# A change to a kernel

A Trainium2 kernel in raw Bass. Each change is traced through the code before it is run; then its result is given, and at the end why.

## The inputs

From the reference program:

~~~python
kernel_name = 'mk_xattn_ffn_d1_seqx_r8_42ee46'
~~~

The reference program's inputs, by name, type and shape:

~~~text
x: float32 [16, 100, 256]
ctx_2048: float32 [16, 1444, 256]
L0_xattn_Wq: float32 [256, 256]
L0_xattn_bq: float32 [256]
L0_xattn_Wkv: float32 [256, 512]
L0_xattn_bkv: float32 [512]
L0_xattn_Wp: float32 [256, 256]
L0_xattn_bp: float32 [256]
L0_ffn_Wr: float32 [256, 8]
L0_ffn_br: float32 [8]
L0_ffn_W1: float32 [256, 1024]
L0_ffn_b1: float32 [1024]
L0_ffn_W2: float32 [1024, 256]
L0_ffn_b2: float32 [256]
L0_ffn_A1: float32 [8, 16, 256]
L0_ffn_B1: float32 [8, 1024, 16]
L0_ffn_A2: float32 [8, 16, 1024]
L0_ffn_B2: float32 [8, 256, 16]
~~~

## The kernel

This version passes the check below. Parts that the changes do not touch are left out, as marked.

~~~python
from contextlib import ExitStack
import concourse.bass as bass
import numpy as np
from concourse import mybir
F32 = mybir.dt.float32
BF16 = mybir.dt.bfloat16
F16 = mybir.dt.float16
ALU = mybir.AluOpType
ACT = mybir.ActivationFunctionType
AX = mybir.AxisListType
RMAX = bass.bass_isa.ReduceOp.max
ds = bass.ds
P = 128
BATCH, SEQ, D = 16, 100, 256
H, HD = 16, 16
NQ = BATCH * SEQ
NK = 16 * 1444
E, R, FF = 8, 16, 1024
DC = D // P
# ... lines 20 to 27 left out
QT_TILES = 13
NQP = QT_TILES * P
XTILES = 16
TPS = 4
STEP = TPS * P
Q_STEPS = XTILES // TPS
K_STEPS = NK // STEP
STEPS = Q_STEPS + K_STEPS + 1
RING = 3
LOOP_AT = Q_STEPS + 1
# ... lines 38 to 46 stand in the diff
BTILES = GROUPS * GT
TILES = BODY_C * BTILES + 1
LASTK = NK - P
DUP = BODY_C * BTILES * P - LASTK
# ... lines 51 to 68 stand in the diff
QROWS = ((0, 0), (16, 1), (32, 2), (48, 0), (64, 1), (80, 0))
NROW = 6 * HD
MROW = NROW + 3
SROWS = (0, 16, 32, 64, 80, 96)
# ... lines 73 to 94 stand in the diff
R_STEPS = 8 + 2 * 9 + 1
class Step:
    def __init__(self, first, i=None):
        self.first, self.i = first, i
        self.n = first if i is None else first + RING * i
        self.r = first % RING
    def uses(self, since):
        u = (self.first - since) // RING + 1
        return u if self.i is None else u + self.i
    def __add__(self, k):
        return Step(self.first + k, self.i)
# ... lines 106 to 113 left out
def has(k, first=0):
    return k.i is not None or first <= k.first < STEPS
def build(nc, x, ctx, Wq, bq, Wkv, bkv, Wp, bp, Wr, br, W1, b1, W2, b2, A1, B1, A2, B2, out):
    stack = ExitStack()
    with stack:
        def sem(name):
            return stack.enter_context(nc.semaphore(name))
        def dram(name, shape, dt):
            return nc.dram_tensor(name, shape, dt, kind="Internal").ap()
        def tensors(st):
# ... lines 124 to 130 stand in the diff
        vx_d = dram("v_int_last", (H, P, HD), F16)
        x_rows, ctx_rows = x.rearrange("b s d -> (b s) d"), ctx.rearrange("b s d -> (b s) d")
        psum = stack.enter_context(nc.psum_tensor("psum", [P, 8, 512], F32))
        sb = tensors(stack)
        identf = sb("identf", [P, P], F32)
        identb = sb("identb", [P, P], BF16)
        ones = sb("ones", [P, HD + 1], F32)
        ones_x = sb("ones_x", [P, HD + 1], F32)
        sel = sb("sel", [P, HD + 1], F32)
# ... lines 140 to 149 left out
        with ExitStack() as st:
# ... lines 151 to 157 left out
            part = [sb(f"part{i}", [P, RING, DC, STEP], BF16) for i in range(3)]
# ... lines 159 to 168 left out
            qintT = sb("qintT", [P, DC, NQP], BF16)
            qstep = sb("qstep", [P, H, XTILES], F32)
        with ExitStack() as st:
            sb = tensors(st)
            K3 = sb("K3", [P, BODY_C * REGION], BF16)
            KX = sb("KX", [P, 2, P], BF16)
            QT = sb("QT", [P, 3, NQ], BF16)
# ... lines 176 to 182 stand in the diff
            m3 = sb("m3", [P, 3, PT + 1], BF16)
            mT = sb("mT", [3 * (PT + 1), P], BF16)
            vwin = sb("vwin", [P, VPARTS, VCH, HD], F16)
            vxw = sb("vxw", [P, HD], F16)
            acc_s = sb("acc_s", [P, QB], F32)
            rsum = sb("rsum", [SEQ, BLOCKS], F32)
            with ExitStack() as st2:
# ... lines 190 to 197 left out
                wp = sb("wp", [P, DC, D], F32)
                bp_r = sb("bp_r", [SEQ, D], F32)
                wr = sb("wr", [P, DC, E], F32)
                br_r = sb("br_r", [SEQ, E], F32)
                w1 = sb("w1", [P, DC, FF], F32)
                w2 = sb("w2", [P, FC, D], F32)
                b1c = sb("b1c", [P, FC], F32)
# ... lines 205 to 211 stand in the diff
        with ExitStack() as st:
            sb = tensors(st)
            x1 = sb("x1", [SEQ, BATCH, D], F32)
            st2n = sb("st2n", [SEQ, 3, BATCH], F32)
            hT = sb("hT", [P, DC, NQ], F32)
            lg = sb("lg", [SEQ, 4, BATCH, E], F32)
            lgs = sb("lgs", [SEQ, 2, BATCH], F32)
            iota_e = sb("iota_e", [SEQ, E], F32)
# ... lines 220 to 239 left out
        pool_passed, sp_passed, pe_passed = sem("pool_passed"), sem("sp_passed"), sem("pe_passed")
# ... lines 241 to 248 left out
        k_turned, part0, rest0, part1, part2 = sem("k_turned"), sem("part0"), sem("rest0"), sem("part1"), sem("part2")
        v_step_max, v_max = sem("v_step_max"), sem("v_max")
        k_stored = [sem(f"k_stored{r}") for r in range(RING)]
# ... lines 252 to 258 stand in the diff
        k1_in, k1x_in = [sem(f"k1_in{r}") for r in range(3)], [sem(f"k1x_in{j}") for j in range(2)]
        qs_in, ql_in, qx_in, kx_in, mx_in = sem("qs_in"), sem("ql_in"), sem("qx_in"), sem("kx_in"), sem("mx_in")
        qs_split = sem("qs_split")
        k_in = [sem(f"k_in{r}") for r in range(3)]
        q_in, m_in = sem("q_in"), sem("m_in")
# ... lines 264 to 266 left out
        s1_ready, s1_free = sem("s1_ready"), sem("s1_free")
        m_step, m3_ready, mt_copied = sem("m_step"), sem("m3_ready"), sem("mt_copied")
        s2_ready, exp_done = sem("s2_ready"), sem("exp_done")
# ... lines 270 to 290 left out
            return psum[:, 2 + j, :]
        ct_psum, kt_psum = psum[:, 0:2, :], psum[:, 6:8, :]
        def qi_psum(c):
# ... lines 294 to 301 stand in the diff
        def block_of(h, b):
            return BLOCKS * h + b
        def groups_before(h, b, c):
            return BODY_C * GROUPS * block_of(h, b) + GROUPS * c
        def tiles_before(h, b, c):
            return TILES * block_of(h, b) + 1 + BTILES * c
        def body_of(h, b, c):
            return BODIES * h + BODY_C * b + c
        def s1_at(h, b, c):
            return PRO_SLOTS + SLOTS_BLOCK * block_of(h, b) + SLOT_AT[c]
# ... lines 312 to 323 left out
        def pool_after(pool):
            with pool.Fori(0, BLOCKS) as b:
                for i in range(ITEMS):
                    f, e, _ = item(i)
                    pool.wait_ge(c_made, AR + ITEMS * b + i + 1)
                    if e == 0:
                        if i < 2:
                            pool.wait_ge(block_done, b)
                        pool.sem_inc(pool_passed, 1)
# ... lines 333 to 337 left out
        def act_after(act):
            act.wait_ge(w_turned, 1)
            act.activation(a1T[:], psum[:, 0, 0:D].rearrange("p (c n) -> p c n", c=DC), ACT.Copy).then_inc(w_ready, 1)
# ... lines 341 to 372 left out
        def dve_after(dve):
# ... lines 374 to 390 left out
            for b in range(BLOCKS):
                dve.wait_ge(o_proj, b + 1)
                at = 2 * (b % 2)
# ... lines 394 to 450 left out
            with dve.Fori(0, BLOCKS) as b:
                dve.wait_ge(combT_ready, 1)
                dve.tensor_copy(combS[:], combT[:, ds(b * QB, QB)]).then_inc(combS_ready, 1)
# ... lines 454 to 457 left out
                for i in range(ITEMS):
                    f, e, _ = item(i)
# ... lines 460 to 469 left out
                dve.tensor_tensor(res[:], psum[0:SEQ, 6:8, :].rearrange("p a (s n) -> p (a s) n", n=D),
                                  x1[:, ds(BLOCKS * b, BLOCKS), :], ALU.add).then_inc(block_done, 1)
        def pe_after(pe):
            pe.wait_ge(loads_done, 1)
            pe.wait_ge(fw_in, FW)
            pe.wait_ge(s1_free, 2 + S1_END + 2)
# ... lines 476 to 530 left out
            pe.sem_inc(c_made, AR)
            pe.sem_inc(mixed, CR)
            pe.sem_inc(t2_done_c, CR // BATCH_I)
            def t2_batch(b, k):
# ... lines 535 to 537 left out
                for f2 in range(2):
                    for g in range(4):
                        i = BATCH_I * k + 2 * g + f2
                        f, e, _ = item(i)
# ... lines 542 to 544 left out
            with pe.Fori(0, BLOCKS) as b:
# ... lines 546 to 575 left out
                for s in range(BLOCKS):
                    at = psum[0:SEQ, 6 + s // 2, s % 2 * D:(s % 2 + 1) * D]
# ... lines 578 to 586 left out
        def _(sp):
# ... lines 588 to 591 left out
            for b in range(BLOCKS):
                rows = x_rows[QB * b:QB * (b + 1), :]
                sp.dma_start(xn[:, PT * b:PT * (b + 1), :], rows[0:MAIN, :].rearrange("(t p) d -> p t d", p=P)).then_inc(x_in, 16)
# ... lines 595 to 606 left out
            def store_v(k):
                if not has(k, Q_STEPS):
                    return
                sp.wait_ge(biased, TPS * (k.n + 1))
                if k.i is None and k.first == STEPS - 1:
                    sp.dma_start(vx32_d[:, :], kv[:, k.r, TPS - 1, D:2 * D]).then_inc(v_stored[k.r], 16)
# ... lines 613 to 615 left out
            def store_k(k):
                if not has(k):
                    return
                for i, made in enumerate((part0, part1, part2)):
                    sp.wait_ge(made, k.n + 1)
                    sp.sem_inc(sp_passed, 1)
                    new = 0
                    if k.i is None and k.first < Q_STEPS:
                        dst = qT_d[i, :, k.first * STEP:(k.first + 1) * STEP]
                    elif k.i is None and k.first == STEPS - 1:
                        new = STEP - NK % STEP
                        dst = kT_d[i, :, NK - STEP + new:NK]
                    else:
                        dst = kT_d[i, :, ds(key_row(k), STEP)]
                    sp.dma_start(dst.rearrange("(c p) n -> p c n", p=P), part[i][:, k.r, :, new:STEP])\
                        .then_inc(k_stored[k.r], 16)
            def slot(k):
                load(k + RING)
                store_v(k)
# ... lines 635 to 643 stand in the diff
                at, size = REGIONS[r]
                for row, i in KROWS:
                    sp.dma_start(K3[row:row + HD, at:at + size],
                                 kT_d[i, ds(head * HD, HD), at:at + size]).then_inc(k_in[r], 16)
            def load_kx(head, parity):
                for row, i in KROWS:
                    sp.dma_start(KX[row:row + HD, parity, :], kT_d[i, ds(head * HD, HD), LASTK:NK]).then_inc(kx_in, 16)
            def load_q(head, ring):
                for row, i in QROWS:
                    queries = QT[row:row + HD, ring, :].rearrange("d (b r) -> d b r", b=BLOCKS)
                    rows = qT_d[i, ds(head * HD, HD), :]
                    sp.dma_start(queries[:, :, 0:MAIN], rows[:, 0:BLOCKS * MAIN].rearrange("d (b r) -> d b r", b=BLOCKS))\
                        .then_inc(q_in, 16)
                    sp.dma_start(queries[:, :, MAIN:QB], rows[:, BLOCKS * MAIN:NQ].rearrange("d (b r) -> d b r", b=BLOCKS))\
# ... lines 658 to 686 stand in the diff
                             vo[:, c % 2, :, :, :].rearrange("p h t d -> p h (t d)")).then_inc(vo_stored[c % 2], 16)
# ... lines 688 to 723 stand in the diff
            sp.dma_start(vx_d.rearrange("h p d -> p h d"), vox[:]).then_inc(vx_stored, 16)
            after_job(4 * CHUNKS - 1)
# ... lines 726 to 732 stand in the diff
            sp.wait_ge(vo_stored[0], 16 * 5)
            sp.wait_ge(vo_stored[1], 16 * 4)
            sp.wait_ge(vx_stored, 16)
# ... lines 736 to 738 left out
            for r in range(1, BODY_C):
# ... lines 740 to 742 left out
            def load_ffn(part):
                if part == 0:
                    sp.dma_start(wp[:], Wp.rearrange("(c p) n -> p c n", p=P)).then_inc(fw_in, 16)
                    sp.dma_start(bp_r[:], bp.partition_broadcast(SEQ)).then_inc(fw_in, 16)
                    sp.dma_start(wr[:], Wr.rearrange("(c p) n -> p c n", p=P)).then_inc(fw_in, 16)
                    sp.dma_start(br_r[:], br.partition_broadcast(SEQ)).then_inc(fw_in, 16)
# ... lines 749 to 764 left out
            def block(h, b, last, turn=-1):
                for c in range(BODY_C):
                    at = s1_at(h, b, c)
                    body = BODY_C * b + c
                    end = turn == BLOCKS - 1 and c == BODY_C - 1
                    nxt = 0 if end else body + 1
                    ahead = 1 if end and not last else 0
                    head = (h + (2 if end else 1)) % H
                    for q in range(VPARTS):
                        if q < 2:
                            after_job(at + EXTRAS[q])
                            sp.sem_inc(sp_passed, 1)
                            load_k1x(head, 2 * nxt + q, q)
                        if q == 1 and end:
                            load_qs(QX, (h + 2) % H, BLOCKS * MAIN, qx_in)
                        if q == 1 and c == BODY_C - 1:
# ... lines 781 to 807 stand in the diff
                        following = h + 1 if turn == BLOCKS - 1 and not last else h
                        sp.dma_start(vxw[:], vx_d[ds(following, 1), :, :].rearrange("a p n -> (a p) n")).then_inc(vxw_in, 16)
                        if turn == 2 and not last:
                            load_kx(h + 1, (h + 1) % 2)
                    if turn == BLOCKS - 1 and not last:
                        load_region(h + 1, c)
            with sp.Fori(0, H - 1) as h:
                sp.wait_ge(q_in, 192 * (h + 2))
                sp.sem_inc(sp_passed, 1)
# ... lines 817 to 819 left out
                for b in range(2, BLOCKS):
                    block(h, b, False, b)
            with sp.Fori(0, 2) as b:
# ... lines 823 to 835 stand in the diff
            for q in range(VPARTS):
                sp.wait_ge(v_in[q], 16 * (BODIES * H + 1))
            sp.wait_ge(vxw_in, 16 * (BLOCKS * H + 1))
            sp.sem_inc(loads_done, 1)
            sp.wait_ge(s1_free, 2 + S1_END + 2)
            sp.dma_start(x1[:], x.rearrange("b s d -> s b d")).then_inc(x1_in, 16)
            with sp.Fori(0, BLOCKS) as b:
                sp.wait_ge(block_done, b + 1)
                sp.dma_start(out.rearrange("b s d -> s b d")[:, ds(BLOCKS * b, BLOCKS), :], res[:]).then_inc(out_stored, 16)
            sp.wait_ge(out_stored, 16 * BLOCKS)
        @block.gpsimd
        def _(pool):
            pool.memset(identf[:], 0.0).then_inc(zeroed, 1)
            pool.memset(identb[:], 0.0).then_inc(zeroed, 1)
            pool.memset(sel[:], 0.0).then_inc(zeroed, 1)
            for w in (ones, ones_x):
                pool.memset(w[:, 0:HD], 0.0).then_inc(zeroed, 1)
                pool.memset(w[:, HD:HD + 1], INT_STEP).then_inc(zeroed, 1)
# ... lines 854 to 860 left out
            for g in range(4):
                pool.affine_select(out=sel[:], in_=sel[:], compare_op=ALU.not_equal, fill=1.0,
                                   base=-32 * g, pattern=[[-1, HD + 1]], channel_multiplier=1).then_inc(zeroed, 1)
                pool.wait_ge(zeroed, 10 + g)
            pool.memset(ones_x[0:DUP, :], 0.0).then_inc(ident_ready, 1)
            def slot(k):
                if has(k):
# ... lines 868 to 870 left out
                    view = kv[:, k.r, :, 0:D].rearrange("p t (h d) -> p t h d", h=H)
# ... lines 872 to 878 left out
                    if k.i is None and k.first < Q_STEPS:
                        pool.wait_ge(qi_kept, k.first + 1)
# ... lines 881 to 884 left out
                if has(j):
                    pool.wait_ge(part1, j.n + 1)
                    if j.i is not None or j.first >= RING:
                        pool.wait_ge(k_stored[j.r], 48 * (j.uses(j.r) - 1))
                    pool.tensor_tensor(part[2][:, j.r, :, :], rest[:, j.r, :, :], part[1][:, j.r, :, :], ALU.subtract)\
# ... lines 890 to 892 left out
            pool.partition_all_reduce(vabs[:], vmax[:], P, RMAX).then_inc(v_absmax, 1)
            pool.wait_ge(k_turned, STEPS)
# ... lines 895 to 902 stand in the diff
            pool.wait_ge(vx_round, 1)
            pool.memset(vox[0:DUP, :, :], 0.0).then_inc(vx_zero, 1)
# ... lines 905 to 919 left out
            pool.sem_inc(f_const, 1)
# ... lines 921 to 924 left out
            pool.wait_ge(vo_stored[0], 16 * 5)
            pool.wait_ge(vo_stored[1], 16 * 4)
# ... lines 927 to 930 left out
            def body(h, b, c):
                if c == 0:
                    pool.wait_ge(exp_done, S2_RING + tiles_before(h, b, 0))
                    pool.wait_ge(pv_done_x, block_of(h, b))
                    pool.sem_inc(pool_passed, 1)
                    pool.tensor_scalar(xhx[:], yx[:], INT_STEP, 0.0, ALU.mult, ALU.add).then_inc(rounded_yx, 1)
                for g in range(GROUPS):
                    pool.wait_ge(exp_done, S2_RING + tiles_before(h, b, c) + GT * (g + 1))
                    pool.wait_ge(pv_done, groups_before(h, b, c) + g + 1)
                    pool.sem_inc(pool_passed, 1)
# ... lines 941 to 945 left out
        def _(act):
# ... lines 947 to 949 left out
            act.mul(wq[:], wq[:], HD ** -0.5).then_inc(wq_scaled, 1)
            act.mul(bq_r[:], bq_r[:], HD ** -0.5).then_inc(wq_scaled, 1)
            def slot(k):
                j = k + 1
                if has(j):
                    act.wait_ge(src_turned, j.n + 1)
                    if j.i is not None or j.first >= RING:
                        act.wait_ge(projected, TPS * (j.n - RING + 1))
                    act.activation(srcT[:, j.r, :, :], ct_psum, ACT.Copy).then_inc(src_copied, 1)
                j = k + -1
                if has(j):
# ... lines 961 to 964 left out
                    act.activation(part[0][:, j.r, :, :], kt_psum, ACT.Copy).then_inc(part0, 1)
                    act.wait_ge(rest0, j.n + 1)
                    act.activation(part[1][:, j.r, :, :], rest[:, j.r, :, :], ACT.Copy).then_inc(part1, 1)
            prep_slots(act, slot)
            act.wait_ge(qi_turned, 1)
            for c in range(DC):
                act.activation(qintT[:, c, :], qi_psum(c)[:, 0:NQP], ACT.Copy).then_inc(qi_copied, 1)
            def mt_copy(turn, head, at, n, buf):
                act.wait_ge(s1_ready, at + n + 2)
                act.wait_ge(m_in, 48 * turn)
                act.wait_ge(mx_in, 48 * head)
                act.activation(mT[:], buf[0:3 * (PT + 1), 0, :].bitcast(BF16)[:, 0:P], ACT.Copy)\
                    .then_inc(mt_copied, 1)
                act.wait_ge(mt_copied, turn + 1)
                act.sem_inc(s1_free, 2)
            mt_copy(0, 0, 0, 4 * CHUNKS, s1_buf(4 * CHUNKS))
            act.wait_ge(vx_stored, 16)
            act.wait_ge(vo_stored[0], 16 * 5)
            act.wait_ge(vo_stored[1], 16 * 4)
# ... lines 984 to 987 left out
            def body(h, b, c):
                if c == 0:
                    act.wait_ge(s2_ready, tiles_before(h, b, 0))
                    act.wait_ge(summed_x, block_of(h, b))
                    act.wait_ge(rounded_yx, block_of(h, b))
                    act.activation(yx[:], s2_bank(S2_RING - 1), ACT.Exp).then_inc(exp_done, 1)
                for s in range(GROUPS):
                    if c == 0 and s == LAG_PV:
                        act.wait_ge(summed, YR + groups_before(h, b, 0))
                        act.wait_ge(pv_done, YR + groups_before(h, b, 0))
                        act.wait_ge(rsum_done, block_of(h, b))
                        act.activation(acc_s[:], ACC, ACT.Copy).then_inc(evicted, 1)
# ... lines 1000 to 1008 stand in the diff
            act.wait_ge(summed, YR + groups_before(H, 0, 0))
            act.wait_ge(pv_done, YR + groups_before(H, 0, 0))
            act.wait_ge(rsum_done, BLOCKS * H)
            act.activation(acc_s[:], ACC, ACT.Copy).then_inc(evicted, 1)
            act_after(act)
        @block.vector
        def _(dve):
# ... lines 1016 to 1037 left out
            def slot(k):
                if has(k):
# ... lines 1040 to 1046 left out
                    for j in range(TPS):
                        dve.wait_ge(projected, TPS * k.n + j + 1)
                        dve.tensor_tensor(kv[:, k.r, j, 0:width], kv_psum(j)[:, 0:width], bias[:], ALU.add)\
                            .then_inc(biased, 1)
                    dve.wait_ge(biased, TPS * (k.n + 1))
# ... lines 1052 to 1088 left out
            dve.tensor_copy(steps[:, :, :, 0:PT], qstep[:, :, 0:PT * BLOCKS].rearrange("p h (b t) -> p h b t", b=BLOCKS))\
                .then_inc(qs_split, 1)
            dve.tensor_copy(steps[:, :, :, PT], qstep[:, :, QT_TILES - 1:QT_TILES].to_broadcast([P, H, BLOCKS]))\
                .then_inc(qs_split, 1)
# ... lines 1093 to 1099 left out
            def job(t, column, at, n, buf):
                dve.wait_ge(s1_ready, at + n + 1)
                dve.tensor_reduce(mpart[:, t, column], buf[:, :, 0:CHALF], AX.XY, ALU.max).then_inc(s1_free, 1)
            def maxima(turn, place, at):
                dve.wait_ge(s1_free, 2 + at)
                steps = 6 * turn
                dve.tensor_reduce(mx[:, 0, :], mpart[:], AX.X, ALU.max).then_inc(m_step, 1)
                dve.wait_ge(m_step, steps + 1)
                dve.tensor_tensor(mx[:, 2, :], mx[:, 0, :],
                                  qstep4[:, ds(place, 1), :].rearrange("p a t -> p (a t)"), ALU.mult).then_inc(m_step, 1)
                dve.wait_ge(m_step, steps + 2)
                dve.tensor_scalar(mx[:, 1, :], mx[:, 2, :], float(np.log(PMAX)), None, ALU.add).then_inc(m_step, 1)
                dve.wait_ge(m_step, steps + 3)
                dve.wait_ge(mt_copied, turn)
                dve.tensor_copy(m3[:, 0, :], mx[:, 1, :]).then_inc(m_step, 1)
                dve.wait_ge(m_step, steps + 4)
                dve.tensor_tensor(mx[:, 2, :], mx[:, 1, :], m3[:, 0, :], ALU.subtract).then_inc(m_step, 1)
                dve.wait_ge(m_step, steps + 5)
                dve.tensor_copy(m3[:, 1, :], mx[:, 2, :]).then_inc(m_step, 1)
                dve.wait_ge(m_step, steps + 6)
                dve.tensor_tensor(m3[:, 2, :], mx[:, 2, :], m3[:, 1, :], ALU.subtract).then_inc(m3_ready, 1)
            def round_values(c):
                dve.wait_ge(vin_scaled, c + 1)
# ... lines 1123 to 1129 stand in the diff
                for t in range(PT + 1):
                    n = (PT + 1) * chunk + t
                    job(t, slice(chunk, chunk + 1), 0, n, s1_buf(n))
                if chunk in ROUND_AT:
                    round_values(ROUND_AT.index(chunk))
            dve.wait_ge(vx_scaled, 1)
            dve.tensor_scalar(vox[:].rearrange("p h d -> p (h d)"), vinx[:], RNE, -RNE, ALU.add, ALU.add)\
                .then_inc(vx_round, 1)
            maxima(0, 0, 4 * CHUNKS)
            for n in range(4 * CHUNKS + 2, PRO_SLOTS):
                i = n - 4 * CHUNKS - 2
# ... lines 1141 to 1147 stand in the diff
                                  rsum[:].unsqueeze(2).to_broadcast([SEQ, BLOCKS, HD]), ALU.mult).then_inc(s1_free, 2)
            def body(h, b, c):
# ... lines 1150 to 1164 stand in the diff
                        outputs(block_of(h, b), at, n)
                        n += 2
            dve.wait_ge(ring_init, 2)
# ... lines 1168 to 1171 left out
        def _(pe):
# ... lines 1173 to 1177 left out
            def slot(k):
# ... lines 1179 to 1190 left out
                if has(k):
# ... lines 1192 to 1194 left out
                    for t in range(TPS):
                        if k.i is not None or k.first >= 1:
                            pe.wait_ge(biased, TPS * (k.n - 1) + t + 1)
# ... lines 1198 to 1214 left out
            pe.wait_ge(biased, TPS * STEPS)
# ... lines 1216 to 1220 left out
            def job(tile, keys, at, n, buf):
                pe.wait_ge(s1_free, at + n + 1)
                for k in range(2):
                    top, end = HALVES[k]
                    last = pe.matmul(buf[:, k, 0:CHALF], tile[top:end, :], keys[top:end, :], start=True, stop=True)
                last.then_inc(s1_ready, 1)
            def tile_of(t, lead):
                if t == PT:
                    return QX[:]
# ... lines 1230 to 1236 stand in the diff
            pe.wait_ge(src_copied, STEPS)
            pe.wait_ge(biased, TPS * STEPS)
            pe.wait_ge(rest0, STEPS)
            pe.sem_inc(s1_free, 2)
            pe.sem_inc(exp_done, S2_RING)
# ... lines 1242 to 1261 stand in the diff
            def turn_out(B, at, n):
# ... lines 1263 to 1269 stand in the diff
                for j in range(GT):
                    last = pe.matmul(ACC[32 * j:32 * j + HD + 1, :], ones[:], y[:, g % YR, j, :],
                                     start=(start and j > 0), stop=True, skip_group_check=True)
                last.then_inc(summed, 1)
            def value_group(before, g):
                if g >= 0 and g % 5 == 0:
                    pe.wait_ge(v_in[g // 5], 16 * (before + 1))
                pe.wait_ge(rounded_y, YR + g + 1 + GROUPS * before)
                for j in range(GT):
                    last = pe.matmul(ACC[32 * j:32 * j + HD, :], vwin[:, g % GROUPS // 5, GT * (g % 5) + j, :],
# ... lines 1280 to 1282 left out
            def body(h, b, c):
                at = s1_at(h, b, c)
                B = block_of(h, b)
                T = tiles_before(h, b, c)
                queries = QT[0:MROW, h % 3, ds(b * QB, QB)]
                pe.wait_ge(k_in[c], 96 * (h + 1))
                if c == 0:
                    pe.wait_ge(m_in, 48 * (B + 1))
                done = extra = 0
# ... lines 1292 to 1298 stand in the diff
                    nonlocal done
                    for _ in range(count):
# ... lines 1301 to 1336 stand in the diff
                        pe.wait_ge(evicted, block_of(h, b) + 1)
                        pe.wait_ge(exp_done, S2_RING + T)
                        pe.matmul(ACC[0:HD + 1, :], ones_x[:], yx[:], start=True, stop=True, skip_group_check=True)\
# ... lines 1340 to 1344 left out
                    if c == 0 and g == 1:
                        pe.wait_ge(vxw_in, 16 * (block_of(h, b) + 1))
                        pe.wait_ge(rounded_yx, block_of(h, b) + 1)
# ... lines 1348 to 1352 left out
                    if c == 0 and s == EPI_SLOT:
                        turn_out(block_of(h, b), at, done)
                        extra = 2
            def head_start(h):
# ... lines 1357 to 1359 left out
                pe.sem_inc(pe_passed, 1)
            bodies(pe, body, head_start)
            pe.wait_ge(exp_done, S2_RING + tiles_before(H, 0, 0) - 1)
# ... lines 1363 to 1390 left out
~~~

## The check

Each version is built for the chip and then run in the instruction-level simulator with its race detector on. The run must end, and the outputs must be finite and agree with the reference within bounds. A version can fail by a data race, a semaphore race, a deadlock, NaN or inf, wrong values, a read of memory that it has not written, or a refusal by the build. The simulator fills memory that was never written with NaN and refuses most reads of bytes that still belong to an earlier tile. The race detector takes semaphore waits and drains, with what follows from them, as order. Queue order serves between TensorE's matmuls and transposes, except in the row-tile case below; on another engine it does not order a compute instruction's write after an earlier compute instruction's read, whatever the distance. It also counts as data races, when nothing orders them, two engines on one PSUM bank and 32-partition quadrant, reads included; two matmuls from different row tiles of one tiling mode into one bank and quadrant; and two Pool instructions in which different Q7 cores both read or both write the same 16 partitions, the cores being counted from each operand's start partition. A wait on an engine's compute instruction covers its earlier compute instructions. Most reads of SBUF or PSUM bytes last written under another tensor's name are refused, padding included.

## Change 1, to the kernel above

~~~diff
--- before.py
+++ after.py
@@ -38,9 +38,10 @@
 LOOP_N = (STEPS - 1 - RING - LOOP_AT) // RING
 BODIES = 12
 CHUNKS = 24
-CSTEP = 962
-CSIZE = NK - (CHUNKS - 1) * CSTEP
-CHALF = CSIZE // 2
+HALF = NK // 2
+CHALF = 489
+CSTEP = (HALF - CHALF) // (CHUNKS - 1)
+assert CSTEP * (CHUNKS - 1) + CHALF == HALF
 BLOCKS, BODY_C = 4, 3
 QB = NQ // BLOCKS
 GROUPS, GT = 15, 4
@@ -51,18 +52,20 @@
 YR = 5
 LAG_SUM, LAG_PV = 1, 2
 S2_RING = 3
+PAIRS = (0, 2)
 PT = 3
 MAIN = PT * P
 TAIL = NQ // 4 - MAIN
-CB = CHUNKS // BODY_C
-LEADC = 3
-LEAD = PT * LEADC
-JOBS = PT * CB + 2
-OWN = JOBS - LEAD
+LEAD = 7
+N_JOBS = (27, 27, 17 + LEAD)
+OWN = N_JOBS[-1] - LEAD
 EXTRAS = (5, 11)
-JOBS_AT = [2, 2, 1, 2, 2, 1, 2, 2, 1, 2, 1, 2, 2, 2, 2]
-SPLIT = (1, 4, 7, 12)
-TURN_AT = 12
+JOBS_AT = ([1 if s in (2, 6, 10) else 2 for s in range(GROUPS)],
+           [1 if s in (2, 6, 10) else 2 for s in range(GROUPS)],
+           [1 if s in (0, 3, 7, 10, 11, 12) else 2 for s in range(GROUPS)])
+SPLIT = ((1, 4, 8, 12, 14), (1, 4, 8, 12, 14), (2, 5, 9, 14))
+LATE = ((), (), (12,))
+MAX_AT, TURN_AT = 10, 12
 REGION = BTILES * P
 REGIONS = [(0, REGION), (REGION, REGION), (2 * REGION, REGION)]
 KROWS = ((0, 0), (16, 0), (32, 0), (48, 1), (64, 1), (80, 2))
@@ -73,22 +76,25 @@
 HALVES = ((0, 48), (64, 112))
 VCH = 20
 VPARTS = GROUPS // 5
-SLOT_AT = (0, JOBS + 2, 2 * JOBS + 2)
-SLOTS_BLOCK = BODY_C * JOBS + 4
+SLOT_AT = (0, N_JOBS[0] + 2, N_JOBS[0] + 2 + N_JOBS[1])
+SLOTS_BLOCK = sum(N_JOBS) + 4
 PRO_SLOTS = 4 * CHUNKS + 2 + LEAD
-K1_PIECES = ((0, CB + LEADC), (CB + LEADC, 2 * CB + LEADC), (2 * CB + LEADC, CHUNKS))
-ROUND_AT = (5, 7, 8, 10, 12, 14, 16, 18, 20)
-assert sum(JOBS_AT) == JOBS and sum(JOBS_AT[:10]) == OWN and CSIZE % 2 == 0 and DUP == 64
+K1_PIECES = ((0, 10), (10, 19), (19, CHUNKS))
+K1_EDGES = (0, CSTEP * 10, CSTEP * 19, HALF)
+ROUND_AT = (5, 7, 9, 11, 13, 15, 17, 19, 21)
+assert [sum(a) for a in JOBS_AT] == list(N_JOBS) and sum(N_JOBS) == PT * CHUNKS + 6
+assert sum(JOBS_AT[-1][:MAX_AT]) == OWN and DUP == 64
 assert Q_STEPS + 1 + RING * LOOP_N <= STEPS - 2
 EPI_SLOT = 6
 def job_of(c, k):
-    if k < OWN:
-        if k in EXTRAS:
-            return PT, EXTRAS.index(k), False
-        i = k - sum(x < k for x in EXTRAS)
-        return i % PT, CB * c + LEADC + i // PT, False
-    i = k - OWN
-    return i % PT, (CB * (c + 1) + i // PT) % CHUNKS, c == BODY_C - 1
+    if c == BODY_C - 1 and k >= OWN:
+        return (k - OWN) % PT, (k - OWN) // PT, True
+    if k in EXTRAS:
+        return PT, EXTRAS.index(k), False
+    i = LEAD + sum(N_JOBS[:c]) - 2 * c + k - sum(x < k for x in EXTRAS)
+    return i % PT, i // PT, False
+def piece_of(chunk):
+    return {0: 0, K1_PIECES[1][0] - 1: 1, K1_PIECES[2][0] - 1: 2}.get(chunk, -1)
 ITEMS = FC * E
 BATCH_I = 8
 AR, CR = 4, 16
@@ -124,7 +130,7 @@
             return lambda name, shape, dt: st.enter_context(nc.sbuf_tensor(name, shape, dt))
         kT_d = dram("kT_parts", (3, D, NK), BF16)
         qT_d = dram("qT_parts", (3, D, XTILES * P), BF16)
-        qi_d = dram("q_int", (D, NQP), BF16)
+        qi_d = dram("q_int", (H, 3, HD, NQP), BF16)
         v32_d = dram("v_float", (K_STEPS, P, TPS * D), F32)
         vx32_d = dram("v_float_last", (P, D), F32)
         v_d = dram("v_int", (H * 9, P, VCH * HD), F16)
@@ -176,7 +182,7 @@
             QS = sb("QS", [P, MAIN], BF16)
             QL = sb("QL", [P, MAIN], BF16)
             QX = sb("QX", [P, P], BF16)
-            K1 = sb("K1", [P, CHUNKS, CHALF], BF16)
+            K1 = sb("K1", [P, HALF], BF16)
             K1X = sb("K1X", [P, 2, CHALF], BF16)
             mpart = sb("mpart", [P, PT + 1, CHUNKS], F32)
             mx = sb("mx", [P, 3, PT + 1], F32)
@@ -205,7 +211,7 @@
                 b2_r = sb("b2_r", [E, D], F32)
             with ExitStack() as st2:
                 sb = tensors(st2)
-                vin = sb("vin", [P, 2, VCH, D], F32)
+                vin = sb("vin", [P, 3, VCH, D], F32)
                 vo = sb("vo", [P, 2, H, VCH, HD], F16)
                 vinx = sb("vinx", [P, D], F32)
                 vox = sb("vox", [P, H, HD], F16)
@@ -252,7 +258,7 @@
         v_stored = [sem(f"v_stored{r}") for r in range(RING)]
         v_absmax, v_scaled = sem("v_absmax"), sem("v_scaled")
         vin_scaled, vo_ready = sem("vin_scaled"), sem("vo_ready")
-        vin_in, vo_stored = [sem(f"vin_in{j}") for j in range(2)], [sem(f"vo_stored{j}") for j in range(2)]
+        vin_in, vo_stored = [sem(f"vin_in{j}") for j in range(3)], [sem(f"vo_stored{j}") for j in range(2)]
         vx_in, vx_scaled, vx_round, vx_zero, vx_stored = sem("vx_in"), sem("vx_scaled"), sem("vx_round"), sem("vx_zero"), sem("vx_stored")
         qi_kept, qs_kept, qi_turned, qi_copied, qi_stored = (
             sem("qi_kept"), sem("qs_kept"), sem("qi_turned"), sem("qi_copied"), sem("qi_stored"))
@@ -294,8 +300,10 @@
             return psum[:, 2 * c:2 * c + 2, :].rearrange("p a n -> p (a n)").bitcast(BF16)
         def s1_buf(n):
             return psum[:, 2 * (n % 2):2 * (n % 2) + 2, :]
-        def job_buf(n):
-            return s1_buf(PRO_SLOTS + n)
+        def job_buf(c, n):
+            return s1_buf(PRO_SLOTS + SLOT_AT[c] + n)
+        def key_window(keys, chunk):
+            return keys[:, CSTEP * chunk:CSTEP * chunk + CHALF]
         def s2_bank(j):
             return psum[:, 4 + j % S2_RING, 0:QB]
         ACC = psum[:, 7, 0:QB]
@@ -635,9 +643,12 @@
                 store_k(k + -1)
             prep_slots(sp, slot)
             sp.wait_ge(qi_copied, DC)
-            sp.dma_start(qi_d.rearrange("(c p) n -> p c n", p=P), qintT[:]).then_inc(qi_stored, 16)
+            for i in range(3):
+                for c in range(DC):
+                    sp.dma_start(qi_d[H // DC * c:H // DC * (c + 1), i, :, :], qintT[:, c, :]).then_inc(qi_stored, 16)
             wait_prep_stores(sp)
-            sp.wait_ge(qi_stored, 16)
+            sp.wait_ge(qi_stored, 48 * DC)
+            sp.wait_ge(qs_split, 2)
             sp.wait_ge(k_turned, STEPS)
             sp.wait_ge(v_max, STEPS - Q_STEPS)
             def load_region(head, r):
@@ -658,29 +669,30 @@
                         .then_inc(q_in, 16)
             def load_qs(dst, head, at, arrived):
                 size = dst.shape[1]
-                for row in SROWS:
-                    sp.dma_start(dst[row:row + HD, :], qi_d[ds(head * HD, HD), ds(at, size)]).then_inc(arrived, 16)
+                for top, end in HALVES:
+                    sp.dma_start(dst[top:end, :], qi_d[ds(head, 1), :, :, ds(at, size)].rearrange("a i d n -> (a i d) n"))\
+                        .then_inc(arrived, 16)
             def load_tiles(dst, h, b, ahead, turn, arrived):
                 if turn < 0:
                     load_qs(dst, (h + (b + ahead) // BLOCKS) % H, (b + ahead) % BLOCKS * MAIN, arrived)
                 else:
                     load_qs(dst, (h + (turn + ahead) // BLOCKS) % H, (turn + ahead) % BLOCKS * MAIN, arrived)
-            def load_k1(head, chunk):
-                piece = [a <= chunk < e for a, e in K1_PIECES].index(True)
-                for k, (top, end) in enumerate(HALVES):
-                    at = chunk * CSTEP + k * CHALF
-                    sp.dma_start(K1[top:end, chunk, :], kT_d[:, ds(head * HD, HD), at:at + CHALF]).then_inc(k1_in[piece], 16)
+            def load_k1(head, piece):
+                first, end = K1_EDGES[piece], K1_EDGES[piece + 1]
+                for k, (top, bottom) in enumerate(HALVES):
+                    sp.dma_start(K1[top:bottom, first:end], kT_d[:, ds(head * HD, HD), HALF * k + first:HALF * k + end])\
+                        .then_inc(k1_in[piece], 16)
             def load_k1x(head, chunk, j):
                 for k, (top, end) in enumerate(HALVES):
-                    keys = ds(chunk * CSTEP + k * CHALF, CHALF)
+                    keys = ds(chunk * CSTEP + HALF * k, CHALF)
                     sp.dma_start(K1X[top:end, j, :], kT_d[:, ds(head * HD, HD), keys]).then_inc(k1x_in[j], 16)
             def after_job(slot):
                 sp.wait_ge(s1_ready, slot + 1)
             def load_vin(c):
-                if c >= 2:
-                    sp.wait_ge(vo_ready, c - 1)
-                sp.dma_start(vin[:, c % 2, :, :].rearrange("p (s t) d -> p s (t d)", t=TPS),
-                             v32_d[VCH // TPS * c:VCH // TPS * (c + 1), :, :].rearrange("s p n -> p s n")).then_inc(vin_in[c % 2], 16)
+                if c >= 3:
+                    sp.wait_ge(vo_ready, c - 2)
+                sp.dma_start(vin[:, c % 3, :, :].rearrange("p (s t) d -> p s (t d)", t=TPS),
+                             v32_d[VCH // TPS * c:VCH // TPS * (c + 1), :, :].rearrange("s p n -> p s n")).then_inc(vin_in[c % 3], 16)
             def store_vo(c):
                 sp.wait_ge(vo_ready, c + 1)
                 sp.dma_start(v_d.rearrange("(h c) p n -> c p h n", c=9)[c, :, :, :],
@@ -688,36 +700,34 @@
             def load_values(q, body):
                 sp.dma_start(vwin[:, q, :, :].rearrange("p t d -> p (t d)"),
                              v_d[ds(body, 1), :, :].rearrange("a p n -> (a p) n")).then_inc(v_in[q], 16)
-            def load_m(part, ring, b):
+            def load_m(ring, b):
                 for r in range(3):
                     sp.dma_start(QT[NROW + r:NROW + r + 1, ring, ds(b * QB, MAIN)].rearrange("r (t c) -> r t c", c=P),
-                                 mT[(PT + 1) * r:(PT + 1) * r + PT, :]).then_inc(part, 16)
+                                 mT[(PT + 1) * r:(PT + 1) * r + PT, :]).then_inc(m_in, 16)
             def load_m_tail(ring):
                 for r in range(3):
                     row = (PT + 1) * r + PT
                     sp.dma_start(QT[NROW + r:NROW + r + 1, ring, :].rearrange("r (b k) -> r b k", b=BLOCKS)[:, :, MAIN:QB],
                                  mT[row:row + 1, 0:BLOCKS * TAIL].rearrange("r (b k) -> r b k", b=BLOCKS)).then_inc(mx_in, 16)
             load_qs(QS, 0, 0, qs_in)
+            load_k1(0, 0)
             load_qs(QX, 0, BLOCKS * MAIN, qx_in)
-            for chunk in range(4):
-                load_k1(0, chunk)
             load_vin(0)
-            for chunk in range(4, K1_PIECES[0][1]):
-                load_k1(0, chunk)
+            load_k1(0, 1)
+            load_vin(1)
+            load_vin(2)
+            load_k1(0, 2)
             load_qs(QL, 0, MAIN, ql_in)
-            load_vin(1)
-            for chunk in range(K1_PIECES[0][1], CHUNKS):
-                load_k1(0, chunk)
+            sp.dma_start(vinx[:], vx32_d[:, :]).then_inc(vx_in, 16)
+            for j in range(2):
+                load_k1x(1, j, j)
             for c in range(9):
+                if c < 6:
+                    load_vin(c + 3)
                 store_vo(c)
-                if c < 7:
-                    load_vin(c + 2)
-                if c == 0:
-                    sp.dma_start(vinx[:], vx32_d[:, :]).then_inc(vx_in, 16)
+                if c == 2:
                     load_q(0, 0)
                     load_kx(0, 0)
-                    for j in range(2):
-                        load_k1x(1, j, j)
                 if c == 4:
                     load_region(0, 0)
             sp.wait_ge(vx_zero, 1)
@@ -726,7 +736,7 @@
             load_qs(QS, 0, MAIN, qs_in)
             load_qs(QX, 1, BLOCKS * MAIN, qx_in)
             sp.wait_ge(mt_copied, 1)
-            load_m(m_in, 0, 0)
+            load_m(0, 0)
             load_m_tail(0)
             after_job(PRO_SLOTS - 1)
             load_qs(QL, 0, 2 * MAIN, ql_in)
@@ -781,27 +791,22 @@
                             after_job(at + OWN - 1)
                             sp.sem_inc(sp_passed, 1)
                             load_tiles(QS, h, b, 2, turn, qs_in)
-                            if turn == 2:
-                                for chunk in range(*K1_PIECES[2]):
-                                    load_k1((h + 1) % H, chunk)
-                        if q == 2:
-                            if c == BODY_C - 1:
-                                sp.wait_ge(mt_copied, block_of(h, b) + 2)
-                                sp.sem_inc(sp_passed, 1)
-                                load_m(m_in, (h + (1 if end else 0)) % 3, 0 if end else b + 1)
-                                if end:
-                                    load_m_tail((h + 1) % 3)
-                                after_job(at + JOBS + 1)
-                                sp.sem_inc(sp_passed, 1)
-                                load_tiles(QL, h, b, 3, turn, ql_in)
-                            if turn == 2 and c < 2:
-                                after_job(at + JOBS - 1 + (2 if c == 0 else 0))
-                                sp.sem_inc(sp_passed, 1)
-                                for chunk in range(*K1_PIECES[c]):
-                                    load_k1((h + 1) % H, chunk)
+                            sp.wait_ge(mt_copied, block_of(h, b) + 2)
+                            sp.sem_inc(sp_passed, 1)
+                            load_m((h + (1 if end else 0)) % 3, 0 if end else b + 1)
+                            if end:
+                                load_m_tail((h + 1) % 3)
+                        if q == 2 and c == BODY_C - 1:
+                            after_job(at + N_JOBS[c] + 1)
+                            sp.sem_inc(sp_passed, 1)
+                            load_tiles(QL, h, b, 3, turn, ql_in)
                         sp.wait_ge(pv_done, YR + groups_before(h, b, c) + 5 * (q + 1))
                         sp.sem_inc(sp_passed, 1)
                         load_values(q, (h + ahead) * 9 + 3 * ((c + 1) % BODY_C) + q)
+                    if turn == 2:
+                        after_job(at + N_JOBS[c] - 1 + (2 if c != 1 else 0))
+                        sp.sem_inc(sp_passed, 1)
+                        load_k1((h + 1) % H, c)
                     if c == 0:
                         sp.wait_ge(pv_done_x, block_of(h, b) + 1)
                         sp.sem_inc(sp_passed, 1)
@@ -823,13 +828,13 @@
                 block(H - 1, b, True)
             for b in range(2, BLOCKS):
                 block(H - 1, b, True, b)
-            for piece, (first, end) in enumerate(K1_PIECES):
-                sp.wait_ge(k1_in[piece], 32 * (end - first) * (H + 1))
+            for piece in range(3):
+                sp.wait_ge(k1_in[piece], 32 * (H + 1))
             for j in range(2):
                 sp.wait_ge(k1x_in[j], 32 * (BODIES * H + 1))
-            sp.wait_ge(qs_in, 96 * (BLOCKS * H + 2))
-            sp.wait_ge(ql_in, 96 * (BLOCKS * H + 2))
-            sp.wait_ge(qx_in, 96 * (H + 2))
+            sp.wait_ge(qs_in, 32 * (BLOCKS * H + 2))
+            sp.wait_ge(ql_in, 32 * (BLOCKS * H + 2))
+            sp.wait_ge(qx_in, 32 * (H + 2))
             sp.wait_ge(q_in, 192 * (H + 1))
             sp.wait_ge(m_in, 48 * (BLOCKS * H + 1))
             sp.wait_ge(mx_in, 48 * (H + 1))
@@ -895,8 +900,8 @@
             wait_prep_stores(pool)
             pool.wait_ge(v_scaled, 2)
             for c in range(9):
-                pool.wait_ge(vin_in[c % 2], 16 * (c // 2 + 1))
-                pool.tensor_tensor(vin[:, c % 2, :, :], vin[:, c % 2, :, :],
+                pool.wait_ge(vin_in[c % 3], 16 * (c // 3 + 1))
+                pool.tensor_tensor(vin[:, c % 3, :, :], vin[:, c % 3, :, :],
                                    vinv[:].unsqueeze(1).to_broadcast([P, VCH, D]), ALU.mult).then_inc(vin_scaled, 1)
             pool.wait_ge(vx_in, 16)
             pool.tensor_tensor(vinx[:], vinx[:], vinv[:], ALU.mult).then_inc(vx_scaled, 1)
@@ -1000,9 +1005,9 @@
                     act.wait_ge(summed, groups_before(h, b, c) + s + 1)
                     act.wait_ge(rounded_y, groups_before(h, b, c) + s + 1)
                     for j in range(GT):
-                        if c == BODY_C - 1 and s == TURN_AT and j == 2:
-                            n = sum(JOBS_AT[:TURN_AT])
-                            mt_copy(block_of(h, b) + 1, h + 1, s1_at(h, b, c), n, job_buf(n))
+                        if c == BODY_C - 1 and s == TURN_AT and j == 0:
+                            n = sum(JOBS_AT[c][:TURN_AT])
+                            mt_copy(block_of(h, b) + 1, h + 1, s1_at(h, b, c), n, job_buf(c, n))
                         act.wait_ge(s2_ready, tiles_before(h, b, c) + GT * s + j + 1)
                         act.activation(y[:, s % YR, j, :], s2_bank(GT * s + j), ACT.Exp).then_inc(exp_done, 1)
             bodies(act, body)
@@ -1123,7 +1128,7 @@
                 if c >= 2:
                     dve.wait_ge(vo_stored[c % 2], 16 * (c // 2))
                 dve.tensor_scalar(vo[:, c % 2, :, :, :].rearrange("p h t d -> p t h d"),
-                                  vin[:, c % 2, :, :].rearrange("p t (h d) -> p t h d", h=H),
+                                  vin[:, c % 3, :, :].rearrange("p t (h d) -> p t h d", h=H),
                                   RNE, -RNE, ALU.add, ALU.add).then_inc(vo_ready, 1)
             dve.wait_ge(qs_split, 2)
             for chunk in range(CHUNKS):
@@ -1141,7 +1146,7 @@
                 job(i % PT, slice(i // PT, i // PT + 1), 0, n, s1_buf(n))
             def outputs(B, at, n):
                 dve.wait_ge(s1_ready, at + n + 2)
-                view = job_buf(n)[0:SEQ, 0, 0:32 * BLOCKS].rearrange("p (s k) -> p s k", k=32)
+                view = job_buf(0, n)[0:SEQ, 0, 0:32 * BLOCKS].rearrange("p (s k) -> p s k", k=32)
                 dve.reciprocal(rsum[:], view[:, :, HD]).then_inc(rsum_done, 1)
                 dve.wait_ge(rsum_done, B + 1)
                 dve.tensor_tensor(O[:, ds(B, 1), :, :].rearrange("p a s d -> p (a s) d"), view[:, :, 0:HD],
@@ -1150,15 +1155,15 @@
                 at = s1_at(h, b, c)
                 n = done = 0
                 for s in range(GROUPS):
-                    if c == BODY_C - 1 and s == 10:
+                    if c == BODY_C - 1 and s == MAX_AT:
                         turn = block_of(h, b) + 1
                         maxima(turn, turn % (BLOCKS * H), at + n)
                     if c == BODY_C - 1 and s == TURN_AT:
                         n += 2
-                    for _ in range(JOBS_AT[s]):
+                    for _ in range(JOBS_AT[c][s]):
                         t, chunk, _ = job_of(c, done)
                         column = ds(2 * (BODY_C * b + c) + chunk, 1) if t == PT else slice(chunk, chunk + 1)
-                        job(t, column, at, n, job_buf(n))
+                        job(t, column, at, n, job_buf(c, n))
                         n += 1
                         done += 1
                     if c == 0 and s == EPI_SLOT:
@@ -1230,7 +1235,7 @@
                 return (QL if lead else QS)[:, t * P:(t + 1) * P]
             def maxima(turn, at, n, buf):
                 pe.wait_ge(m3_ready, turn + 1)
-                pe.wait_ge(s1_free, at + n + 2)
+                pe.wait_ge(s1_free, at + n + 1)
                 pe.transpose(buf[0:3 * (PT + 1), 0, :].bitcast(BF16)[:, 0:P], m3[:].rearrange("p a t -> p (a t)"),
                              identb[:]).then_inc(s1_ready, 2)
             pe.wait_ge(main_init, 1)
@@ -1242,20 +1247,19 @@
             pe.sem_inc(summed, YR - LAG_SUM)
             pe.sem_inc(rounded_y, YR)
             pe.sem_inc(pv_done, YR - LAG_PV)
-            pe.wait_ge(qs_in, 96)
-            pe.wait_ge(qx_in, 96)
+            pe.wait_ge(qs_in, 32)
+            pe.wait_ge(qx_in, 32)
             for chunk in range(CHUNKS):
-                for piece, (first, end) in enumerate(K1_PIECES):
-                    if first == chunk:
-                        pe.wait_ge(k1_in[piece], 32 * (end - first))
+                if piece_of(chunk) >= 0:
+                    pe.wait_ge(k1_in[piece_of(chunk)], 32)
                 for t in range(PT + 1):
                     n = (PT + 1) * chunk + t
-                    job(tile_of(t, False), K1[:, chunk, :], 0, n, s1_buf(n))
+                    job(tile_of(t, False), key_window(K1, chunk), 0, n, s1_buf(n))
             maxima(0, 0, 4 * CHUNKS, s1_buf(4 * CHUNKS))
-            pe.wait_ge(ql_in, 96)
+            pe.wait_ge(ql_in, 32)
             for n in range(4 * CHUNKS + 2, PRO_SLOTS):
                 i = n - 4 * CHUNKS - 2
-                job(tile_of(i % PT, True), K1[:, i // PT, :], 0, n, s1_buf(n))
+                job(tile_of(i % PT, True), key_window(K1, i // PT), 0, n, s1_buf(n))
             pe.wait_ge(ones_ready, 2)
             pe.wait_ge(ring_init, 2)
             pe.wait_ge(v_in[VPARTS - 1], 16)
@@ -1263,7 +1267,7 @@
                 pe.wait_ge(evicted, B + 1)
                 pe.wait_ge(s1_free, at + n + 1)
                 for s in range(BLOCKS):
-                    last = pe.matmul(job_buf(n)[0:SEQ, 0, 32 * s:32 * s + HD + 1], acc_s[:, s * SEQ:(s + 1) * SEQ], sel[:],
+                    last = pe.matmul(job_buf(0, n)[0:SEQ, 0, 32 * s:32 * s + HD + 1], acc_s[:, s * SEQ:(s + 1) * SEQ], sel[:],
                                      start=True, stop=True, skip_group_check=True)
                 last.then_inc(s1_ready, 2)
             def sum_group(g, start):
@@ -1292,7 +1296,10 @@
                 def score_tile(s, j):
                     if s < GROUPS:
                         t = GT * s + j
-                        pe.wait_ge(exp_done, T + t + 1)
+                        if j in PAIRS:
+                            pe.wait_ge(exp_done, T + t + 2)
+                        elif j - 1 not in PAIRS:
+                            pe.wait_ge(exp_done, T + t + 1)
                         pe.matmul(s2_bank(t), K3[0:MROW, c * REGION + t * P:c * REGION + (t + 1) * P], queries,
                                   start=True, stop=True).then_inc(s2_ready, 1)
                 def next_jobs(count):
@@ -1301,36 +1308,34 @@
                         t, chunk, lead = job_of(c, done)
                         if t == PT:
                             if c == 0 and chunk == 0:
-                                pe.wait_ge(qx_in, 96 * (h + 2))
+                                pe.wait_ge(qx_in, 32 * (h + 2))
                             pe.wait_ge(k1x_in[chunk], 32 * (body_of(h, b, c) + 1))
                             keys = K1X[:, chunk, :]
                         else:
-                            keys = K1[:, chunk, :]
-                        if done == 0:
-                            if c == 0:
-                                pe.wait_ge(qs_in, 96 * (B + 2))
-                            else:
-                                pieces = K1_PIECES[c][1] - K1_PIECES[c][0]
-                                pe.wait_ge(k1_in[c], 32 * pieces * ((B + 1) // BLOCKS + 1))
-                        if done == OWN and c == BODY_C - 1:
-                            pe.wait_ge(ql_in, 96 * (B + 2))
-                            pe.wait_ge(k1_in[0], 32 * K1_PIECES[0][1] * ((B + 2) // BLOCKS + 1))
-                        job(tile_of(t, lead), keys, at, done + extra, job_buf(done + extra))
+                            keys = key_window(K1, chunk)
+                            if c == 0 and done == 0:
+                                pe.wait_ge(qs_in, 32 * (B + 2))
+                            if lead and done == OWN:
+                                pe.wait_ge(ql_in, 32 * (B + 2))
+                            if t == 0 and piece_of(chunk) >= 0:
+                                pe.wait_ge(k1_in[piece_of(chunk)], 32 * ((B + (2 if lead else 1)) // BLOCKS + 1))
+                        job(tile_of(t, lead), keys, at, done + extra, job_buf(c, done + extra))
                         done += 1
                 for s in range(GROUPS):
                     if s == 0 and c == 0:
                         pe.wait_ge(exp_done, T + S2_RING - 1)
                         pe.matmul(s2_bank(S2_RING - 1), KX[0:MROW, h % 2, :], queries, start=True, stop=True)\
                             .then_inc(s2_ready, 1)
+                    if c == BODY_C - 1 and s == TURN_AT:
+                        maxima(B + 1, at, done, job_buf(c, done))
+                        extra = 2
                     score_tile(s, 0)
                     score_tile(s, 1)
-                    if c == BODY_C - 1 and s == TURN_AT:
-                        maxima(B + 1, at, done, job_buf(done))
-                        extra = 2
-                    next_jobs(1 if s in SPLIT else JOBS_AT[s])
+                    if s not in LATE[c]:
+                        next_jobs(1 if s in SPLIT[c] else JOBS_AT[c][s])
                     score_tile(s, 2)
                     score_tile(s, 3)
-                    if s in SPLIT:
+                    if s in SPLIT[c] or s in LATE[c]:
                         next_jobs(1)
                     g = s - LAG_SUM
                     if c == 0 and g == 1:
~~~

### Trace

1. Hunks in order.
- Constants: chunks now index one half of the keys (HALF, CSTEP, CHALF), with uneven job counts per body (N_JOBS, JOBS_AT, SPLIT, LATE).
- Slots: SLOT_AT, PRO_SLOTS, K1_PIECES, K1_EDGES, ROUND_AT, job_of and piece_of.
- DRAM: qi_d becomes (H,3,HD,NQP).
- SBUF: K1 becomes [P, HALF]; vin becomes a ring of 3, with three vin_in semaphores.
- PSUM: job_buf takes the body; key_window is new.
- SP: qi stores, load_qs, load_k1, load_vin, the prologue order, block() and the final waits.
- Pool: the vin ring. ACT: mt_copy moves from j == 2 to j == 0.
- DVE: vin ring, MAX_AT, buffer choice.
- PE: the transpose waits for `s1_free` at `at + n + 1` instead of `+ 2` and stands before the tiles of slot 12; exp_done is waited in pairs; the K1/QS/QL waits are rewritten.

2. Arithmetic. NK = 23104, HALF = 11552, CSTEP = 11063/23 = 481, and 481*23+489 = 11552. A window of 489 fp32 fits one bank. JOBS_AT sums are 27, 27, 24; the first ten of body 2 sum to 17 = OWN. 27+27+24 = 78 = 72+6. The asserts hold.

3. job_of. The first body runs i = 7..31 (chunks 2..10), the second i = 32..56 (chunks 10..18), the third i = 57..71 (chunks 19..23). The lead covers i = 0..6. All 72 jobs appear once. Extras at k = 5 and 11 lie below OWN.

4. Does a window cross a piece edge? Edges are 0, 4810, 9139, 11552. Chunk 9 reads 4329..4817, eight columns into piece 1; chunk 18 reads 8658..9146, into piece 2. `piece_of` returns 1 at chunk 9 and 2 at chunk 18, so the waits come early enough. For B = 4h+2 the lead waits k1_in[0] >= 32*(h+2), the initial load plus h+1 reloads. At B = 4h+3, chunk 9 waits 32*(h+2) on piece 1. These match.

5. Overwriting K1 while it is read? At turn 2, piece 0 loads after s1_ready reaches at+29, all of body 0, whose jobs include chunk 9. Chunk 10 starts at 4810, outside piece 0. Piece 1 loads after at+27 of body 1, whose last job is chunk 18. Piece 2 loads after at+26 of body 2. Closed by `after_job(at + N_JOBS[c] - 1 + (2 if c != 1 else 0))`.

6. Query tiles. Each qi store maps partition p of chunk c to head 8c + p//16; six stores give 96 = 48*DC. load_qs reads 48 contiguous rows of (i d) into rows 0..47 and 64..111, and two DMAs give 32. QS has two initial loads plus one per block, against waits of 32*(B+2); QL is the same. QS is reloaded after s1_ready at+17, the end of its readers.

7. vin. load_vin(c) for c >= 3 waits vo_ready c-2, which means rounding of c-3 is done. Pool waits vin_in[c%3] >= 16*(c//3+1). vin grows by 20480 B. The left-out allocations prevent a full total. The printed tensors of this scope come to about 171 KB, which leaves room. Printed users of the overlaid space wait for vo_stored.

8. Buffers. PRO_SLOTS = 105, SLOT_AT = (0, 29, 56), SLOTS_BLOCK = 82. job_buf follows absolute slot parity. The epilogue comes at done = 12 in body 0 and takes two slots, so parity continues. SPLIT slots all hold two jobs and LATE slot 12 holds one.

9. exp_done pairs. For global tile u, `T + t + 2` means tiles through u-2 are exponentiated, so u and u+1 both have free banks. For (12,2) the needed exp is (12,0), behind mt_copy, whose transpose PE issues before (12,0). For (12,0) it is (11,2), before mt_copy. No cycle. SP now waits for mt_copied at q == 1, which no producer of mt_copied depends on within that body.

10. The turn in body 2. PE reaches s = 12 with done = 17+1+1 = 19. It waits m3_ready, then `pe.wait_ge(s1_free, at + n + 1)`, at+20. With the two initial credits, that means jobs through slot 17 are freed. Slot 19 shares the buffer of slot 17, so the PSUM write is safe.

11. What about the free of slot 18? DVE computes m3 at MAX_AT = 10, before jobs 17 and 18, so m3_ready says nothing of slot 18. Its increment, `.then_inc(s1_free, 1)` in job, takes the count from at+20 to at+21. The former `+ 2` made PE wait for that increment before the transpose.

12. After the transpose ACT waits `s1_ready, at + n + 2`, copies, waits mt_copied and runs `act.sem_inc(s1_free, 2)`. Nothing there waits for DVE's job 18: m_in and mx_in concern the earlier turn, and exp, summed, rounded_y and pv_done come from ACT, PE and Pool. The two increments, DVE +1 and ACT +2, are therefore unordered from at+20.

13. Which waits see them? PE's next job is slot 21, waiting `at + done + extra + 1` = at+22. The count may go 20, 22, 23 or 20, 21, 23. The wait may pass with or without the DVE increment. Slot 22 waits at+23, where the last increment is either ACT's or DVE's. Is memory harmed? Value 22 needs ACT's two, since DVE alone reaches 21; value 23 needs both, since DVE's slot-21 free follows its slot-18 free. Buffers stay safe, but wait at+22 is a partial sum over increments from two engines that nothing orders.

14. Is the prologue turn the same? There maxima runs only after `dve.wait_ge(s1_free, 2 + at)` = 98, so all 96 frees precede m3_ready and the relaxed wait is harmless. The race is in each block's body 2, first in block 0 at slot 19.

15. Weighing. Job mapping, piece edges, ring counts, query loads and exp pairs all close, and no data race or wrong value follows. The one open place is s1_free: dropping `+ 2` to `+ 1` removed the order between DVE's slot-18 free and ACT's double free, and waits at+22 and at+23 can be met through different increments. Values would still come out right, so a pass remains possible if the detector reasons by required sums. The forecast is a semaphore race at the first in-loop turn.

Verdict before the run: it fails with a semaphore race (chance of passing: 39 in 100).

### Result

The version passed the check. It also gave the right result on a Trainium2 chip.

## Why change 1 passed

A near version failed with a data race:

~~~text
RaceCondition: Single-core race (core 0)
WRITE(vin) without proper synchronization with prior op READ(qstep) which is DVE instruction #560, but this WRITE is only synchronized with DVE instructions through #559. The current op is SDMA packets on HWDGE queue of SP (qSPDynamicHW) engines 0,1,2,3,4,5,6,7,8,9,10,11,12,13,14,15 (#270 on engine 0).
Prior Instruction I-5091 : DVE TensorCopy wait:S[qs_kept]>=4 out=[dt.float32@qstep4_set:[[256, 128], [4, 64], [1, 3]]] in=[dt.float32@qstep_set:[[256, 128], [16, 16], [1, 12]]]  update:S[qs_split]++1
[cut]
~~~

From that version to this one:

~~~diff
--- before.py
+++ after.py
@@ -649,4 +649,5 @@
             wait_prep_stores(sp)
             sp.wait_ge(qi_stored, 48 * DC)
+            sp.wait_ge(qs_split, 2)
             sp.wait_ge(k_turned, STEPS)
             sp.wait_ge(v_max, STEPS - Q_STEPS)
~~~

The riskiest new access is SP's load into `vin`. This tensor grows from `[P, 2, VCH, D]` to `[P, 3, VCH, D]`, or 20480 bytes more per partition, and shares SBUF with tensors of the scope closed before it, `qstep` among them. DVE still reads `qstep` in the two copies that end in `.then_inc(qs_split, 1)`.

The prologue now issues `load_vin(0)`, `load_vin(1)` and `load_vin(2)` early, and `load_vin` waits for `vo_ready` only from `c >= 3`. What protects `qstep` is `sp.wait_ge(qs_split, 2)`, placed before all these loads.

The near version differs by that line alone. Its message names `WRITE(vin)` against `READ(qstep)` by DVE instruction #560, with SP ordered only through #559. I-5091 is the first of the two copies and updates `qs_split`. That the larger `vin` is what reached `qstep` is likely; the message gives no addresses.

The deciding rule is the check's: semaphore waits make order between engines, and reused bytes need it.

The looser transpose wait also holds. `at + 20` needs slot 17 freed, the last user of slot 19's buffer. After it, `at + 22` always needs ACT's two, and `at + 23` needs both ACT's two and DVE's one.

The trace in hindsight. Step 13 went wrong. It found that "Value 22 needs ACT's two" and "value 23 needs both", then still spoke of "a partial sum over increments from two engines that nothing orders". Counted out, the count goes 20, 22, 23 or 20, 21, 23. ACT's increment crosses 22 in both. At 23 the last to arrive varies, but the set required does not, and DVE's free of slot 21 cannot stand in for its free of slot 18, because DVE makes it later. Steps 13 to 15 treated the unordered increments, which step 12 found rightly, as a race.

Step 7 is incomplete. "Printed users of the overlaid space wait for `vo_stored`" covers only the later tensors. It never asked who had held the bytes before `vin`, and step 1 left out the added `sp.wait_ge(qs_split, 2)`. The closed scope prints `qstep`, and DVE's copies from it print `qs_split`, so both the risk and its closure could be read before the run. The job, piece and query counts stand.

To carry over. When a tensor in reused SBUF grows or is loaded earlier, list the last readers of the previous scope's tensors and find the loader's wait for each. When two engines increment one semaphore unordered, check for each wait whether its value can be reached by different sets of increments before calling it a race.
